# A change to a kernel

A Trainium2 kernel in raw Bass. Each change is traced through the code before it is run; then its result is given, and at the end why.

## The inputs

From the reference program:

~~~python
kernel_name = 'mk_gps_d1_gnn_r8_e88e23'
~~~

The reference program's inputs, by name, type and shape:

~~~text
x: float32 [6250, 256]
src: int32 [100000]
dst: int32 [100000]
L0_gnn_W1: float32 [256, 256]
L0_gnn_att_src1: float32 [4, 64]
L0_gnn_att_dst1: float32 [4, 64]
L0_gnn_b1: float32 [256]
L0_gnn_W2: float32 [256, 256]
L0_gnn_att_src2: float32 [4, 64]
L0_gnn_att_dst2: float32 [4, 64]
L0_gnn_b2: float32 [256]
L0_mix_Wqkv: float32 [1536, 256]
L0_mix_Wout: float32 [256, 512]
L0_mix_bout: float32 [256]
L0_ffn_gate_w: float32 [256, 16]
L0_ffn_gate_b: float32 [16]
L0_ffn_w1: float32 [16, 256, 512]
L0_ffn_b1: float32 [16, 512]
L0_ffn_w2: float32 [16, 512, 256]
L0_ffn_b2: float32 [16, 256]
L0_ffn_gamma: float32 [256]
L0_ffn_beta: float32 [256]
~~~

## The kernel

This version passes the check below. Parts that the changes do not touch are left out, as marked.

~~~python
from contextlib import ExitStack
import numpy as np
import concourse.bass as bass
from concourse import mybir
F32 = mybir.dt.float32
BF16 = mybir.dt.bfloat16
I32 = mybir.dt.int32
U32 = mybir.dt.uint32
ALU = mybir.AluOpType
ACT = mybir.ActivationFunctionType
AX = mybir.AxisListType
ds = bass.ds
P = 128
N = 6250
E = 100000
C = 256
H = 4
CH = C // H
NT = (N + P - 1) // P
# ... lines 20 to 27 left out
GW = C + H
# ... lines 29 to 37 left out
NX = 16
# ... lines 39 to 82 left out
    skewed(eng, NT, BUFS, BUFS, 1, [(o, told(step)) for o, step in stages])
# ... lines 84 to 87 left out
def build(nc, a, out):
# ... lines 89 to 95 left out
    xf_d = scratch("xf_d", ((NT + 1) * P, GW))
    moe_d = scratch("moe_d", ((NT + 1) * P, C))
    spare_d = scratch("spare_d", (2, P, P))
    weights_in = nc.alloc_semaphore(name="weights_in")
    with ExitStack() as top:
# ... lines 101 to 119 left out
        w1 = sb("w1", [P, NX, 2, FF])
        acc = sb("acc", [P, NT + 3, GW])
        extra = acc[:, NT, 0:4 * (NT + 1)].rearrange("p (t c) -> p t c", c=4)
        with ExitStack() as gnn:
            identb = sb("identb", [P, P], BF16, gnn)
            iota = sb("iota", [P, P], BF16, gnn)
            mixM = sb("mixM", [P, 2, C], F32, gnn)
# ... lines 127 to 132 left out
            attention = (xnT_d, eps, wkvT, wq, woutT, zmix, sq, ks, vs, xnT, dotsT, mixM)
# ... lines 134 to 152 left out
            combine = (a, xnT_d, xf_d, moe_d, ident, ones, eps, mixM, hot, extra, w1, weights_in, ahead)
# ... lines 154 to 160 left out
        with ExitStack() as ffn:
            w2 = sb("w2", [P, NX, FF // P, C], F32, ffn)
            b1T = sb("b1T", [P, NX, FF // P], F32, ffn)
            stage(order, a, xf_d, ident, ones, hot, extra, token, expert_f, expert, landed, acc, w1, w1e, w2, b1T, weights_in)
            stage(experts, a, xf_d, moe_d, spare_d, ident, expert, expert_f, token, landed, w1, w1e, w2, b1T, acc, weights_in)
        stage(finish, a, moe_d, out, eps, ident, acc)
    nc.clear_and_free_semaphores([weights_in])
def prepare_edges(nc, a, srcp, ident, identb, ones, iota, eps, code, lower, upper, first_tile, passes, sem):
    with ExitStack() as ctx:
# ... lines 170 to 182 left out
        rows = sb("rows", [1, 2 * P])
# ... lines 184 to 195 left out
        s = {n: sem("e_" + n) for n in ("filled", "loaded", "stored", "consts", "steps", "turned", "rowed", "spread", "tiled", "zeroed")}
# ... lines 197 to 200 left out
        def _(sp):
            sp.dma_start(srcp[0:E].rearrange("(p f) -> p f", p=P // 4), a["src"].rearrange("(p f) -> p f", p=P // 4)).then_inc(s["stored"], 16)
            sp.wait_ge(s["filled"], 3)
            sp.dma_start(srcp[E:NC * CE].rearrange("(p t) -> p t", t=KT), zero_i[0:P - REST, :]).then_inc(s["stored"], 16)
# ... lines 205 to 208 left out
            sp.wait_ge(s["stored"], 32)
# ... lines 210 to 220 left out
        def _(dve):
# ... lines 222 to 239 left out
            dve.wait_ge(s["turned"], 1)
            chain.link(dve.tensor_copy(rows[:], ps[0:1, 0:2 * P]))
            chain.link(dve.tensor_copy(rows_i[:], rows[:, 0:P]))
            chain.link(dve.tensor_scalar(start_i[:], rows_i[:], P - 1, None, ALU.bitwise_and))
            chain.link(dve.tensor_copy(spread_row[:, 0, :], rows[:, 0:NC]))
            dve.tensor_copy(spread_row[:, 1, :], start_i[:, 0:NC]).then_inc(s["rowed"], 1)
            chain.link(dve.tensor_scalar(first_tile[:], rows_i[:, 0:NC], 7, None, ALU.arith_shift_right))
            chain.link(dve.tensor_tensor(span[:], rows[:, P:2 * P], rows[:, 0:P], ALU.subtract))
# ... lines 248 to 254 left out
            chain.link(dve.tensor_tensor(due[:, 0:NC], rows[:, 0:NC], due[:, 0:NC], ALU.subtract))
# ... lines 256 to 272 left out
        def _(pe):
# ... lines 274 to 276 left out
            pe.transpose(ps[0:1, P:2 * P], ends[:, 1:2], ident[:]).then_inc(s["turned"], 1)
            pe.wait_ge(s["rowed"], 1)
            pe.matmul(ps2[:, 0:2 * NC], ones[0:1, :], spread_row[:].rearrange("o a k -> o (a k)"), start=True, stop=True).then_inc(s["spread"], 1)
def project_inputs(nc, a, xnT_d, table, ident, eps, acc, dtab, dotsT, wkvT, wq, woutT, wext1, sem):
    with ExitStack() as ctx:
# ... lines 282 to 301 left out
        loaded, steps, turned, moved = sem("i_loaded"), sem("i_steps"), sem("i_turned"), sem("i_moved")
# ... lines 303 to 316 left out
        def _(dve):
# ... lines 318 to 325 left out
            for g in range(6):
                dve.wait_ge(turned, g + 1)
# ... lines 328 to 339 left out
        def _(pe):
            pe.wait_ge(loaded, 144)
            for g in range(6):
# ... lines 343 to 350 left out
                ins.then_inc(turned, 1)
        first_block.close()
        s = {n: sem("i_" + n) for n in ("x_in0", "x_in1", "x_in2", "x_in3", "xT_out0", "xT_out1", "xT_out2", "xT_out3", "xT_ps", "xT", "h_ps", "h_out",
                                        "h_stored", "stats", "root", "xn", "first", "norm", "tick")}
        block2 = ctx.enter_context(nc.Block())
        @block2.sync
        def _(sp):
            def load(i, q):
# ... lines 359 to 362 left out
            tiles(sp, (0, load))
# ... lines 364 to 371 left out
        def _(dve):
            first, norm = Chain(dve, s["first"]), Chain(dve, s["norm"])
            def stats(i, q):
# ... lines 375 to 377 left out
                dve.bn_aggr(mv[:, q % 2, :], st[:, q % 2, :]).then_inc(s["stats"], 1)
            def normalise(i, q):
                norm.at(i)
                dve.wait_ge(s["root"], i + 1)
# ... lines 382 to 385 left out
            tiles(dve, (1, normalise), (0, stats))
        @block2.scalar
        def _(act):
            def project(i, q):
# ... lines 390 to 392 left out
            def root(i, q):
                act.wait_ge(s["stats"], i + 1)
                act.activation(rs[:, q % 2, 0:1], mv[:, q % 2, 1:2], ACT.Sqrt, bias=eps[:, 0:1]).then_inc(s["root"], 1)
            def turned(i, q):
# ... lines 397 to 403 left out
            tiles(act, (0, root), (1, turned), (1, store_x), (2, project))
# ... lines 405 to 407 left out
        def _(pe):
            def project(i, q):
# ... lines 410 to 415 left out
            def turn(i, q):
# ... lines 417 to 422 left out
            tiles(pe, (1, turn), (2, project))
# ... lines 424 to 434 left out
def bounds(nc, layer, ident, ones, acc, dtab, own, peak, parts, wide, sem):
    with ExitStack() as ctx:
# ... lines 437 to 447 left out
        s = {n: sem(f"bd{layer}_{n}") for n in ("steps", "ends", "turned", "diagonal", "spread")}
        block = ctx.enter_context(nc.Block())
        @block.vector
        def _(dve):
# ... lines 452 to 458 left out
            dve.wait_ge(s["turned"], 1)
# ... lines 460 to 474 left out
        def _(pe):
            pe.wait_ge(s["ends"], 1)
            pe.transpose(ps[0:2 * H, 0:P], ends[:], ident[:]).then_inc(s["turned"], 1)
# ... lines 478 to 482 left out
def maxima(nc, layer, srcp, table, ident, identb, iota, own, peak, parts, wide, windows, sem):
    with ExitStack() as ctx:
# ... lines 485 to 508 left out
        s = {n: sem(f"m{layer}_{n}") for n in ("idx_in", "dwin", "g_in", "pass", "hot", "turned", "hotT", "targets", "placed", "placedT",
                                               "read", "steps", "ends", "tick")}
        block = ctx.enter_context(nc.Block())
        def passes_over(eng, begin, step, end=None):
            rounds = eng.value_load(passes[0:1, 0:1], min_val=1, max_val=NT + 1)
            with eng.Fori(0, rounds) as r:
# ... lines 515 to 538 left out
        def _(dve):
            chain = Chain(dve, s["steps"])
            STEPS = 10
            def step(g, c):
# ... lines 543 to 549 left out
                dve.wait_ge(s["targets"], g + 1)
# ... lines 551 to 586 left out
        def _(act):
            def step(g, c):
                act.wait_ge(s["turned"], g + 1)
# ... lines 590 to 593 left out
        def _(pe):
            def step(g, c):
# ... lines 596 to 598 left out
                ins.then_inc(s["turned"], 1)
# ... lines 600 to 603 left out
                ins.then_inc(s["targets"], 1)
# ... lines 605 to 611 left out
def gat_edges(nc, layer, srcp, table, identb, iota, acc, own, peak, parts, windows, attention, last, sem):
    with ExitStack() as ctx:
# ... lines 614 to 634 left out
        if attention:
            xnT_d, eps, wkvT, wq, woutT, zmix, sq, ks, vs, xnT, dotsT, mixM = attention
            a, table_out, ident, dtab, wext, scratch = last
# ... lines 638 to 646 left out
        else:
            a, xnT_d, xf_d, moe_d, ident, ones, eps, mixM, pair_hot, extra, w1, weights_in, scratch = last
# ... lines 649 to 659 left out
            hidden, xf, xfT, beta, gate = part(C), part(C), part(C), part(C), part(2 * NX).rearrange("p (k e) -> p k e", k=2)
# ... lines 661 to 671 left out
        names = ["idx_in0", "idx_in1", "idx_in2", "idx_in3", "g_in0", "g_in1", "g_in2", "g_in3", "hot", "turned", "hotT", "hotf", "targets", "dwin", "own", "own_weights",
                 "own_terms", "target_read", "logits", "weights", "scaled", "added", "acc", "pass", "dests", "dest_steps", "vsteps", "logit_steps", "tick",
                 "nears", "constants", "rden", "hidden", "fin_turned", "end"]
        if attention:
            names += ["xn_in0", "xn_in1", "keys_ps", "values_ps", "squared", "kvsum", "kvroot", "ks", "vs", "dots", "key",
                      "relu", "projected", "out", "stored"]
        else:
            names += ["x_in0", "x_in1", "mixed", "halves", "moments", "yb", "root", "inverse", "scale", "xf", "stored", "xfT", "gated",
# ... lines 680 to 684 left out
        def chunks(eng, begin, end, *stages):
            rounds = eng.value_load(passes[0:1, 0:1], min_val=1, max_val=NT + 1)
            with eng.Fori(0, rounds) as r:
                def told(step):
                    return lambda c, k, u: step(r * NC + c, c, k, k % 2, r * len(range(k, NC, SLOTS)) + u)
                def tile_of(step):
                    def even(c, k, u):
                        if k % 2 == 0:
                            b = k // 2
                            step(r * NT + (u * TURN + b), u * TURN + b, b, r * len(range(b, NT, TURN)) + u)
                    return even
                begin(r)
                skewed(eng, NC, SLOTS, 2, 2, [(o, tile_of(step) if by_tile else told(step)) for o, step, *by_tile in stages])
                end(r)
            return rounds
        def nothing(r):
            pass
        def new_pass(eng):
            return lambda r: hold(eng, s["pass"], r * 2 + 2, s["tick"])
        def new_dest(eng):
            return lambda r: hold(eng, s["dests"], r + 1, s["tick"])
        def both_new(eng):
            def begin(r):
                new_pass(eng)(r)
                new_dest(eng)(r)
            return begin
        def dest_of(eng, i):
            return eng.value_load(dest[0:1, ds(i, 1)], min_val=0, max_val=NT + 2)
        @block.sync
        def _(sp):
            def load(g, c, q, par, use):
                sp.wait_ge(s["logits"], g + 1)
                sp.dma_start(idx[:, q, :], srcp[ds(c * CE, CE)].rearrange("(p t) -> p t", t=KT)).then_inc(s[f"idx_in{q}"], 16)
            sp.sem_inc(s["stored"], PER_STORE)
            if attention:
                for kc in range(2):
                    sp.dma_start(bias[:, kc:kc + 1], a["L0_gnn_b1"][kc * P:(kc + 1) * P].rearrange("(p o) -> p o", o=1)).then_inc(s["constants"], 16)
                def load_x(t, i, b, use):
# ... lines 723 to 733 stand in the diff
                sp.dma_start(beta, a["L0_ffn_beta"].rearrange("(o c) -> o c", o=1).to_broadcast([P, C])).then_inc(s["constants"], 16)
                sp.dma_start(gate, a["L0_ffn_gate_w"].rearrange("(k p) e -> p k e", p=P)).then_inc(s["constants"], 16)
                sp.dma_start(gbias, a["L0_ffn_gate_b"].rearrange("(o e) -> o e", o=1).to_broadcast([P, NX])).then_inc(s["constants"], 16)
                def load_x(t, i, b, use):
                    n = rows_of(i)
# ... lines 739 to 749 stand in the diff
            hold(sp, s["stored"], rounds * (PER_STORE * NT) + PER_STORE, s["tick"])
        @block.gpsimd
        def _(pool):
            steps = Chain(pool, s["dest_steps"])
            def dests():
                pool.tensor_scalar(dest[:], iota[0:1, 0:NT], behind[:, 0:1], float(NT + 2), ALU.add, ALU.min).then_inc(s["dests"], 1)
            def gather(g, c, q, par, use):
                pool.wait_ge(s[f"idx_in{q}"], 16 * use + 16)
                hold(pool, s["added"], g + 1, s["tick"])
                for k in range(KT):
                    pool.indirect_dma_start(out=G[:, q, k, :], out_offset=None, in_=table,
                                            in_offset=bass.IndirectOffsetOnAxis(ap=idx[:, q, k:k + 1], axis=0)).then_inc(s[f"g_in{q}"], 16)
            def next_dests(r):
                hold(pool, s["stored"], r * (PER_STORE * NT) + PER_STORE * (NT + 1), s["tick"])
                pool.tensor_scalar(behind[:], behind[:], -SPREAD, None, ALU.add).then_inc(s["dest_steps"], 1)
                hold(pool, s["dest_steps"], r + 2, s["tick"])
                dests()
            if not attention:
                pool.iota(number_i[:], pattern=[[1, NX]], base=0, channel_multiplier=0).then_inc(s["number"], 1)
            steps.link(pool.tensor_scalar(behind[:], passes[:], -1.0, SPREAD, ALU.add, ALU.mult))
            dests()
            chunks(pool, nothing, next_dests, (0, gather))
        @block.vector
        def _(dve):
            dve.sem_inc(s["logits"], SLOTS)
            dve.sem_inc(s["target_read"], 1)
            dve.sem_inc(s["acc"], 4)
            dve.tensor_copy(code_r[:], code[:]).then_inc(s["pass"], 1)
            dve.tensor_copy(window_tile[:], first_tile[:]).then_inc(s["pass"], 1)
            dve.tensor_tensor(own[:], own[:], peak[:], ALU.subtract).then_inc(s["own"], 1)
            dve.wait_ge(s["own_weights"], 1)
            for h in range(H):
                f = acc[:, 0:NT, h * CH:(h + 1) * CH]
                dve.tensor_tensor(f, f, acc[:, 0:NT, C + h:C + h + 1].to_broadcast([P, NT, CH]), ALU.mult).then_inc(s["own_terms"], 1)
            dve.wait_ge(s["own_terms"], H)
            chain, nears = Chain(dve, s["vsteps"]), Chain(dve, s["nears"])
            nears.link(dve.tensor_scalar(closing[:], passes[:], -SPREAD, NT + 2 * SPREAD, ALU.mult, ALU.add))
            STEPS = 1
            logit = Chain(dve, s["logit_steps"])
            target, maximum = (both[:].rearrange("p (k g) h -> p k g h", g=2)[:, :, g, :] for g in range(2))
            def one_hot(g, c, q, par, use):
                for k in range(KT):
                    dve.tensor_scalar(hot[:, par, k, :], iota[:], code_r[:, ds(c * KT + k, 1)], None, ALU.is_equal).then_inc(s["hot"], 1)
# ... lines 793 to 799 stand in the diff
                dve.wait_ge(s["target_read"], g + 2)
                dve.wait_ge(s[f"g_in{q}"], 16 * KT * use + 16 * KT)
# ... lines 802 to 807 stand in the diff
                dve.tensor_tensor(f, f, w, ALU.mult).then_inc(s["scaled"], 1)
            def gain(g, c, q, par, use):
                first = dve.value_load(window_tile[0:1, ds(c, 1)], min_val=0, max_val=NT)
                dve.wait_ge(s["added"], g + 1 + SLOTS)
                for half_of, mask in enumerate((lower, upper)):
                    dve.wait_ge(s["acc"], g * 2 + 4)
                    into = acc[:, ds(first + half_of, 1), :].rearrange("p o f -> p (o f)")
                    dve.scalar_tensor_tensor(into, psA[:, par, 0:GW], mask[:, ds(c, 1)], into, ALU.mult, ALU.add).then_inc(s["acc"], 1)
            def denominators(t, i, b, use):
                dve.wait_ge(s["hidden"], t + 1)
                if attention:
                    dve.wait_ge(s["out"], t * 2 + 2)
                hold(dve, s["acc"], t * 4 + (8 if isinstance(i, int) and i == NT - 1 else 10), s["tick"])
                d = dest_of(dve, i)
                dve.reciprocal(rden[:], acc[:, ds(d, 1), C:GW].rearrange("p o h -> p (o h)")).then_inc(s["rden"], 1)
            def next_pass(r):
                dve.wait_ge(s["acc"], r * (2 * NC) + 2 * NC + 4)
                dve.tensor_scalar(code_r[:], code_r[:], -SPREAD, None, ALU.add).then_inc(s["pass"], 1)
                nears.at(r * 3 + 1)
                nears.link(dve.tensor_scalar(window_tile[:], window_tile[:], 1.0, closing[:, 0:1], ALU.add, ALU.max))
                nears.link(dve.tensor_scalar(closing[:], closing[:], SPREAD, None, ALU.add))
                nears.link(dve.tensor_scalar(window_tile[:], window_tile[:], NT, None, ALU.min))
                dve.sem_inc(s["pass"], 1)
            if attention:
                def sums(t, i, b, use):
                    dve.wait_ge(s["squared"], t + 1)
                    dve.tensor_reduce(ss[:, 0, :], sq.rearrange("p a (g d) -> p (a g) d", d=MD), AX.X, ALU.add).then_inc(s["kvsum"], 1)
                def keys(t, i, b, use):
                    key.at(t * 2)
                    dve.wait_ge(s["kvroot"], t + 1)
                    key.link(dve.reciprocal(ss[:, 2, :], ss[:, 1, :]))
                    key.link(dve.tensor_tensor(rkv[:], ss[:, 2, 0:MH], ss[:, 2, MH:2 * MH], ALU.mult))
                    dve.wait_ge(s["dots"], t + TURN)
                    dve.tensor_tensor(ks.rearrange("p (g d) -> p g d", d=MD), psKV[:, 0, :].rearrange("p (g d) -> p g d", d=MD),
                                      rkv[:].rearrange("p (g d) -> p g d", d=1).to_broadcast([P, MH, MD]), ALU.mult).then_inc(s["ks"], 1)
# ... lines 843 to 849 stand in the diff
                        dve.tensor_scalar(dotsT[h * MD:(h + 1) * MD, hp, h * MD:(h + 1) * MD], psM[h * MD:(h + 1) * MD, hp * P + h * MD:hp * P + (h + 1) * MD],
                                          1.0 / N, None, ALU.mult).then_inc(s["end"], 1)
                dve.wait_ge(s["end"], 9)
                dve.tensor_copy(zmix.rearrange("p k f -> p (k f)"), psKV[:].rearrange("p a f -> p (a f)")).then_inc(s["end"], 1)
                dve.wait_ge(s["end"], 11)
                dve.tensor_copy(mixM[:].rearrange("p k f -> p (k f)"), psM[:, 0:2 * C])
            else:
                steps = Chain(dve, s["end"])
                def stats(t, i, b, use):
                    hold(dve, s["mixed"], t + 1 + TURN, s["tick"])
                    dve.bn_stats(st, psY[:, 0:C]).then_inc(s["halves"], 1)
                    hold(dve, s["halves"], t + 1, s["tick"])
                    dve.bn_aggr(mv, st).then_inc(s["moments"], 1)
                def with_beta(t, i, b, use):
                    d = dest_of(dve, i)
                    dve.wait_ge(s["yb"], t + 1)
                    dve.tensor_tensor(acc[:, ds(d, 1), 0:C].rearrange("p o f -> p (o f)"), psY[:, 0:C], beta, ALU.add).then_inc(s["yb"], 1)
                def scales(t, i, b, use):
                    dve.wait_ge(s["root"], t + 1)
                    dve.reciprocal(rs[:, 1:2], rs[:, 0:1]).then_inc(s["inverse"], 1)
                    dve.wait_ge(s["inverse"], t + 1)
                    dve.scalar_tensor_tensor(rs[:, 2:3], mv[:, 0:1], -1.0, rs[:, 1:2], ALU.mult, ALU.mult).then_inc(s["scale"], 1)
                dve.wait_ge(s["number"], 1)
                steps.link(dve.tensor_copy(number[:], number_i[:]))
# ... lines 874 to 880 stand in the diff
                for k in range(2):
                    l = masked if k else logits
                    h = pair_hot[:, :, k, :]
                    steps.link(dve.tensor_reduce(top[:, :, k], l, AX.X, ALU.max))
                    steps.link(dve.tensor_tensor(h, l, top[:, :, k:k + 1].to_broadcast([P, NT, NX]), ALU.not_equal))
                    steps.link(dve.scalar_tensor_tensor(h, h, float(NX), wide, ALU.mult, ALU.add))
                    steps.link(dve.tensor_reduce(which[:, :, k], h, AX.X, ALU.min))
                    steps.link(dve.tensor_tensor(h, wide, which[:, :, k:k + 1].to_broadcast([P, NT, NX]), ALU.is_equal))
                    if k == 0:
                        steps.link(dve.scalar_tensor_tensor(masked, h, -3e38, logits, ALU.mult, ALU.add))
                dve.tensor_tensor(gap[:], top[:, :, 1], top[:, :, 0], ALU.subtract).then_inc(s["gap"], 1)
                dve.wait_ge(s["exp"], 1)
                steps.link(dve.tensor_scalar(one[:], gap[:], 1.0, None, ALU.add))
                steps.link(dve.reciprocal(one[:], one[:]))
                steps.link(dve.tensor_tensor(extra[:, 0:NT, 0], one[:], gap[:], ALU.mult))
                dve.tensor_tensor(extra[:, 0:NT, 1], one[:], extra[:, 0:NT, 0], ALU.subtract)
                dve.tensor_copy(extra[:, 0:NT, 2], which[:, :, 0])
                dve.memset(extra[:, 0:NT, 3], 0.0)
                dve.memset(extra[:, NT, :], 0.0)
        @block.scalar
        def _(act):
            act.sem_inc(s["hotT"], 1)
            act.sem_inc(s["hidden"], 1)
            act.wait_ge(s["own"], 1)
            act.activation(acc[:, 0:NT, C:GW], own[:, 0:NT, :], ACT.Exp).then_inc(s["own_weights"], 1)
            def floats(g, c, q, par, use):
                act.wait_ge(s["hot"], g * KT + KT)
                act.wait_ge(s["added"], g + 1)
                act.activation(hotf[:, q, :, :], hot[:, par, :, :], ACT.Copy).then_inc(s["hotf"], 1)
            def turned(g, c, q, par, use):
                act.wait_ge(s["turned"], g + 1)
                act.activation(hotT[:, par, :, :], psT[:], ACT.Copy).then_inc(s["hotT"], 1)
            def exps(g, c, q, par, use):
                act.wait_ge(s["logits"], g + 1 + SLOTS)
                act.activation(G[:, q, :, C:GW], t[:], ACT.Exp).then_inc(s["weights"], 1)
                act.activation(psW[:, 0:KT * H].rearrange("p (k h) -> p k h", h=H), t[:], ACT.Exp).then_inc(s["weights"], 1)
            def divide(t, i, b, use):
                d = dest_of(act, i)
                act.wait_ge(s["rden"], t + 1)
                if not attention:
                    act.wait_ge(s["yb"], t + 1)
                act.wait_ge(s["fin_turned" if attention else "mixed"], t + (1 if attention else TURN))
                for h in range(H):
                    ins = act.activation(hidden[:, h * CH:(h + 1) * CH], acc[:, ds(d, 1), h * CH:(h + 1) * CH].rearrange("p o f -> p (o f)"), ACT.Copy, scale=rden[:, h:h + 1])
                ins.then_inc(s["hidden"], 1)
            if attention:
                def squares(t, i, b, use):
                    act.wait_ge(s["keys_ps"], t + 1 + TURN)
                    act.wait_ge(s["values_ps"], t + 1 + TURN)
                    act.wait_ge(s["kvsum"], t + 1)
                    act.activation(sq, psKV[:], ACT.Square).then_inc(s["squared"], 1)
                    act.wait_ge(s["dots"], t + 1)
                    act.activation(vs[b], psKV[:, 1, :], ACT.Copy).then_inc(s["vs"], 1)
                def roots(t, i, b, use):
                    act.wait_ge(s["kvsum"], t + 2)
                    act.activation(ss[:, 1, :], ss[:, 0, :], ACT.Sqrt, bias=eps[:, 0:1], scale=1.0 / MD).then_inc(s["kvroot"], 1)
                def relu(t, i, b, use):
                    act.wait_ge(s["fin_turned"], t + 2)
                    act.wait_ge(s["projected"], t + 1)
                    for kc in range(2):
                        ins = act.activation(hidT[:, kc, :], psF[:, kc * P:(kc + 1) * P], ACT.Relu, bias=bias[:, kc:kc + 1])
                    ins.then_inc(s["relu"], 1)
                def copies(t, i, b, use):
                    d = dest_of(act, i)
                    act.wait_ge(s["projected"], t + 2)
                    act.wait_ge(s["stored"], t * 16 + 16)
# ... lines 947 to 956 stand in the diff
                def root(t, i, b, use):
                    act.wait_ge(s["moments"], t + 1)
                    act.activation(rs[:, 0:1], mv[:, 1:2], ACT.Sqrt, bias=eps[:, 0:1]).then_inc(s["root"], 1)
                def normalise(t, i, b, use):
                    act.wait_ge(s["scale"], t + 1)
                    act.wait_ge(s["fin_turned"], t + 1)
                    act.wait_ge(s["stored"], t * 32 + 32)
                    act.activation(xf, psY[:, 0:C], ACT.Identity, bias=rs[:, 2:3], scale=rs[:, 1:2]).then_inc(s["xf"], 1)
                def xf_turned(t, i, b, use):
                    act.wait_ge(s["fin_turned"], t + 2)
                    act.wait_ge(s["gated"], t + 1)
                    act.activation(xfT, psX[:, 0:2 * P], ACT.Copy).then_inc(s["xfT"], 1)
# ... lines 969 to 978 stand in the diff
        def _(pe):
            pe.sem_inc(s["added"], SLOTS)
            pe.sem_inc(s["fin_turned"], 1)
            def targets(g, c, q, par, use):
                pe.wait_ge(s["dwin"], g + 1)
                pe.wait_ge(s["hotT"], g + 2)
                pe.wait_ge(s["target_read"], g + 1)
                if attention and later(c, 1):
                    pe.wait_ge(s["scaled"], g)
                for k in range(KT):
                    ins = pe.matmul(psD[:, 2 * k:2 * k + 2, :, :].rearrange("p g c h -> p (g c h)"), hotT[:, par, k, :], dwin[:, par, :], start=True, stop=True)
                ins.then_inc(s["targets"], 1)
            def turn(g, c, q, par, use):
                pe.wait_ge(s["hot"], g * KT + KT)
                pe.wait_ge(s["hotT"], g + 1)
                for k in range(KT):
                    ins = pe.transpose(psT[:, k, :], hot[:, par, k, :], identb[:])
                ins.then_inc(s["turned"], 1)
            def add(g, c, q, par, use):
                pe.wait_ge(s["hotf"], g + 1)
                pe.wait_ge(s["scaled"], g + 1)
                pe.wait_ge(s["acc"], g * 2 + 2)
                for k in range(KT):
                    ins = pe.matmul(psA[:, par, 0:GW], hotf[:, q, k, :], G[:, q, k, :], start=(k == 0), stop=(k == KT - 1))
                ins.then_inc(s["added"], 1)
            if attention:
                def values(t, i, b, use):
                    pe.wait_ge(s[f"xn_in{b}"], 16 * use + 16)
                    pe.wait_ge(s["vs"], t + 1)
                    for kc in range(2):
                        ins = pe.matmul(psKV[:, 1, :], xnT[b][:, kc * P:(kc + 1) * P], wkvT[:, kc, 1, :], start=(kc == 0), stop=(kc == 1))
                    ins.then_inc(s["values_ps"], 1)
                def keys(t, i, b, use):
                    pe.wait_ge(s["ks"], t + 1)
                    for kc in range(2):
                        ins = pe.matmul(psKV[:, 0, :], xnT[b][:, kc * P:(kc + 1) * P], wkvT[:, kc, 0, :], start=(kc == 0), stop=(kc == 1))
                    ins.then_inc(s["keys_ps"], 1)
                def dots(t, i, b, use):
                    pe.wait_ge(s["ks"], t + 2)
                    pe.wait_ge(s["vs"], t + 2)
                    r = rows_of(i)
                    for hp in range(4):
                        ins = pe.matmul(psM[:, hp * P:(hp + 1) * P], vs[b][0:r, hp * P:(hp + 1) * P], ks[0:r, hp * P:(hp + 1) * P],
                                        start=(not later(i, 1) and hp == 0), stop=(r == LAST), skip_group_check=True)
                    ins.then_inc(s["dots"], 1)
                def fin_turn(t, i, b, use):
                    pe.wait_ge(s["hidden"], t + 2)
                    pe.wait_ge(s["out"], t * 2 + 4)
                    for kc in range(2):
                        ins = pe.transpose(psF[:, kc * P:(kc + 1) * P], hidden[:, kc * P:(kc + 1) * P], ident[:])
                    ins.then_inc(s["fin_turned"], 1)
                def project(t, i, b, use):
                    pe.wait_ge(s["relu"], t + 1)
                    for kc in range(2):
                        ins = pe.matmul(psF[:, 0:HW], hidT[:, kc, :], wext[:, kc, :], start=(kc == 0), stop=(kc == 1))
                    ins.then_inc(s["projected"], 1)
                pe.sem_inc(s["dots"], TURN)
# ... lines 1036 to 1042 stand in the diff
                ins.then_inc(s["end"], 1)
                pe.wait_ge(s["end"], 10)
                for kc in range(2):
                    for hp in range(4):
                        ins = pe.matmul(psM[:, kc * C:(kc + 1) * C], wq[:, hp, kc * P:(kc + 1) * P], zmix[:, hp, :], start=(hp == 0), stop=(hp == 3))
                ins.then_inc(s["end"], 1)
            else:
                def mix(t, i, b, use):
                    pe.wait_ge(s[f"x_in{b}"], 32 * use + 32)
                    pe.wait_ge(s["hidden"], t + 2)
                    pe.wait_ge(s["xf"], t + 1)
                    for kc in range(2):
                        pe.matmul(psY[:, 0:C], xnT[b][:, kc * P:(kc + 1) * P], mixM[:, kc, :], start=(kc == 0), stop=False)
                    pe.matmul(psY[:, 0:C], ident[:], x[b], start=False, stop=False)
                    pe.matmul(psY[:, 0:C], ones[0:1, :], bias[0:1, 0:C], start=False, stop=False)
                    pe.matmul(psY[:, 0:C], ident[:], hidden, start=False, stop=True).then_inc(s["mixed"], 1)
                def fin_turn(t, i, b, use):
                    pe.wait_ge(s["xf"], t + 2)
                    pe.wait_ge(s["xfT"], t + 1)
                    for kc in range(2):
                        ins = pe.transpose(psX[:, kc * P:(kc + 1) * P], xf[:, kc * P:(kc + 1) * P], ident[:])
                    ins.then_inc(s["fin_turned"], 1)
                def gates(t, i, b, use):
                    pe.wait_ge(s["xfT"], t + 2)
                    pe.wait_ge(s["gate_logits"], t + 1)
                    for kc in range(2):
                        ins = pe.matmul(psG[:, 0:NX], xfT[:, kc * P:(kc + 1) * P], gate[:, kc, :], start=(kc == 0), stop=(kc == 1))
                    ins.then_inc(s["gated"], 1)
                pe.sem_inc(s["mixed"], TURN)
# ... lines 1072 to 1078 stand in the diff
            return ctx.enter_context(nc.sbuf_tensor(name, shape, dt))
        GROUP = 3
        groups = [range(g, min(g + GROUP, NT)) for g in range(0, NT, GROUP)]
        rest = w1e[:].rearrange("p a k f -> p (a k f)")[:, NT * 2 * NX:]
        b1, across, before, number = rest[0:NX * FF // P, 0:P], rest[:, P:2 * P], rest[:, 2 * P:3 * P], rest[:, 3 * P:3 * P + NT]
        work = sb("order_work", [P, 4 * NT * NX])
        size = NT * NX
        rank, both = (work[:, o:o + size].rearrange("p (t e) -> p t e", e=NX) for o in (0, 3 * size))
        total, carry = (work[:, o:o + size].rearrange("p (e t) -> p e t", t=NT) for o in (size, 2 * size))
        picked = both
        slots = work[:, 0:4 * GROUP * P].rearrange("p (b m f) -> p b m f", b=2, f=P)
        places = work[:, 4 * GROUP * P:4 * GROUP * (P + XT)].rearrange("p (b m f) -> p b m f", b=2, f=XT)
        none, found = work[:, 0:XT], work[:, XT:2 * XT]
        prev = sb("xprev", [P, NX])
        count = sb("xcount", [P, NX])
        count_i = sb("xcount_i", [P, NX], I32)
        ntiles = sb("ntiles", [P, NX])
        upto = sb("upto", [P, NX])
        columns = sb("xcolumns", [NX, 2])
        before_i = sb("xbefore_i", [1, XT], I32)
        earlier, idle = acc[0:1, NT + 1, 0:XT], acc[0:1, NT + 1, XT:2 * XT]
        past = sb("past", [NX, XT])
        first = sb("xfirst", [P, NX])
        row = work[:, size:size + 2 * NT].rearrange("p (t k) -> p t k", k=2)
        row_i = sb("row_i", [P, NT, 2], I32)
        part_i = sb("part_i", [P, NT, 2], I32)
        listed = 4 * GROUP * (P + XT)
        slot, tile = (work[:, listed + 2 * NT * k:listed + 2 * NT * (k + 1)].rearrange("p (t k) -> p t k", k=2) for k in range(2))
        number_i = sb("onumber_i", [P, NT], I32)
        across_i = sb("across_i", [P, P], I32)
        spare = sb("ospare", [P, 1])
        ps = [ctx.enter_context(nc.psum_tensor(f"ops{n}", [P, 512], F32)) for n in range(4)]
        psL = ctx.enter_context(nc.psum_tensor("opsL", [P, 512], F32))
        psB = ctx.enter_context(nc.psum_tensor("opsB", [P, 512], F32))
        psE = ctx.enter_context(nc.psum_tensor("opsE", [P, 512], F32))
        s = {n: sem("o_" + n) for n in ("consts", "steps", "both", "ranked", "pads", "slots", "places", "tokens", "listed", "b1", "b1T", "extra",
                                        "upto", "column", "past", "owner")}
        block = ctx.enter_context(nc.Block())
# ... lines 1117 to 1119 left out
        def _(sp):
            sp.dma_start(xf_d.rearrange("(t p) c -> p t c", p=P)[:, :, C:GW], extra).then_inc(s["extra"], 16)
# ... lines 1122 to 1235 left out
def experts(nc, a, xf_d, moe_d, spare_d, ident, expert, expert_f, token, landed, w1, w1e, w2, b1T, acc, weights_in, sem):
    with ExitStack() as ctx:
# ... lines 1238 to 1251 left out
        s = {n: sem("x_" + n) for n in ("x0", "x1", "x2", "x3", "turned", "xT", "w1e", "hid_ps", "hidT", "o_ps", "o", "b2_0", "b2_1", "scaled", "summed0", "summed1", "source", "target", "share", "tick")}
# ... lines 1253 to 1268 left out
        def _(act):
            def turned(j, q):
                act.wait_ge(s["turned"], j + 1)
# ... lines 1272 to 1285 left out
            pairs(act, (0, weights), (0, turned), (3, scale))
        @block.vector
        def _(dve):
# ... lines 1289 to 1294 left out
            def relu(j, q):
# ... lines 1296 to 1302 left out
            def number(j, q):
                if later(j, BUFS):
                    hold(dve, s["turned"], j - BUFS + 1, s["tick"])
# ... lines 1306 to 1317 left out
            pairs(dve, (0, number), (6, number_again), (6, result), (3, shares), (4, relu))
        @block.tensor
        def _(pe):
            def turn(j, q):
# ... lines 1322 to 1326 left out
                ins.then_inc(s["turned"], 1)
# ... lines 1328 to 1346 left out
            pairs(pe, (0, turn), (3, down), (1, up))
        @block.gpsimd
        def _(pool):
            def gather(j, q):
                hold(pool, s["source"], j + 1, s["tick"])
                pool.indirect_dma_start(out=x[:, q, :], out_offset=None, in_=xf_d,
                                        in_offset=bass.IndirectOffsetOnAxis(ap=source[:, q:q + 1], axis=0)).then_inc(s[f"x{q}"], 16)
            def add(j, q):
# ... lines 1355 to 1359 left out
                pool.indirect_dma_start(out=moe_d, out_offset=bass.IndirectOffsetOnAxis(ap=target[:, q % 2:q % 2 + 1], axis=0),
# ... lines 1361 to 1366 left out
def finish(nc, a, moe_d, out, eps, ident, acc, sem):
    with ExitStack() as ctx:
# ... lines 1369 to 1380 left out
        s = {n: sem("f_" + n) for n in ("loaded", "halves", "stats", "root", "reciprocal", "centred", "inverse", "summed", "o", "tick")}
# ... lines 1382 to 1388 left out
        def _(sp):
            sp.dma_start(gamma[:], a["L0_ffn_gamma"].rearrange("(o e) -> o e", o=1).to_broadcast([P, C])).then_inc(s["loaded"], 16)
            def load(i, q):
                if later(i, DEEP):
                    sp.wait_ge(s["centred"], i - DEEP + 1)
                sp.dma_start(moe[:, q, :], moe_d[ds(i * P, P), :]).then_inc(s[f"moe{q}"], 16)
            deep(sp, (0, load))
        @block.gpsimd
        def _(pool):
            def store(i, q):
                r = rows_of(i)
                pool.wait_ge(s["o"], i + 1)
                pool.dma_start(out[ds(i * P, r), :], o[0:r, q, :]).then_inc(s[f"out{q}"], 16)
            deep(pool, (0, store))
# ... lines 1403 to 1405 left out
        def _(act):
            def root(i, q):
                act.wait_ge(s["stats"], i + 1)
                act.activation(rs[:, q % BUFS, 0:1], mv[:, q % BUFS, 1:2], ACT.Sqrt, bias=eps[:, 0:1]).then_inc(s["root"], 1)
# ... lines 1410 to 1419 left out
            deep(act, (4, copy), (1, root), (2, invert))
        @block.vector
        def _(dve):
            def stats(i, q):
                dve.wait_ge(s[f"moe{q}"], (i - q) * 2 + 16)
                dve.bn_stats(st[:, q % BUFS, :], moe[:, q, :]).then_inc(s["halves"], 1)
            def moments(i, q):
                if later(i, BUFS):
                    dve.wait_ge(s["root"], i - BUFS + 1)
                    dve.wait_ge(s["centred"], i - BUFS + 1)
                hold(dve, s["halves"], i + 1, s["tick"])
                dve.bn_aggr(mv[:, q % BUFS, :], st[:, q % BUFS, :]).then_inc(s["stats"], 1)
            def centre(i, q):
                dve.wait_ge(s["stats"], i + 1)
# ... lines 1434 to 1436 left out
            def invert(i, q):
                dve.wait_ge(s["root"], i + 1)
# ... lines 1439 to 1442 left out
            deep(dve, (1, moments), (0, stats), (2, invert), (2, centre))
# ... lines 1444 to 1471 left out
~~~

## The check

Each version is built for the chip and then run in the instruction-level simulator with its race detector on. The run must end, and the outputs must be finite and agree with the reference within bounds. A version can fail by a data race, a semaphore race, a deadlock, NaN or inf, wrong values, a read of memory that it has not written, or a refusal by the build. The simulator fills memory that was never written with NaN and refuses most reads of bytes that still belong to an earlier tile.

## Change 1, to the kernel above

~~~diff
--- before.py
+++ after.py
@@ -723,11 +723,7 @@
                     sp.wait_ge(s["values_ps"], t + 1)
                     sp.wait_ge(s["keys_ps"], t + 1)
                     sp.dma_start(xnT[b], xnT_d[ds(i, 1), :, :].rearrange("o p f -> (o p) f")).then_inc(s[f"xn_in{b}"], 16)
-                def store(t, i, b, use):
-                    d = dest_of(sp, i)
-                    sp.wait_ge(s["out"], t * 2 + 6)
-                    sp.dma_start(table_out[ds(i * P, P), :], acc[:, ds(d, 1), :].rearrange("p o f -> p (o f)")).then_inc(s["stored"], 16)
-                rounds = chunks(sp, both_new(sp), nothing, (0, load), (0, load_x, True), (8, store, True))
+                rounds = chunks(sp, nothing, nothing, (0, load), (1, load_x, True))
             else:
                 sp.dma_start(bias[0:1, 0:C], a["L0_gnn_b2"].rearrange("(o c) -> o c", o=1)).then_inc(s["constants"], 16)
                 sp.dma_start(bias[0:1, C:2 * C], a["L0_mix_bout"].rearrange("(o c) -> o c", o=1)).then_inc(s["constants"], 16)
@@ -739,11 +735,8 @@
                     sp.wait_ge(s["mixed"], t + 1)
                     sp.dma_start(x[b][0:n, :], a["x"][ds(i * P, n), :]).then_inc(s[f"x_in{b}"], 16)
                     sp.dma_start(xnT[b], xnT_d[ds(i, 1), :, :].rearrange("o p f -> (o p) f")).then_inc(s[f"x_in{b}"], 16)
-                def store(t, i, b, use):
-                    sp.wait_ge(s["xf"], t + 2)
-                    sp.dma_start(xf_d[ds(i * P, P), 0:C], xf).then_inc(s["stored"], 16)
-                    sp.dma_start(moe_d[ds(i * P, P), :], xf).then_inc(s["stored"], 16)
-                rounds = chunks(sp, both_new(sp), nothing, (0, load), (3, load_x, True), (8, store, True))
+                rounds = chunks(sp, nothing, nothing, (0, load), (6, load_x, True))
+                sp.wait_ge(s["xf"], 2)
                 for rows in (xf_d, moe_d):
                     sp.dma_start(rows[NT * P:(NT + 1) * P, 0:C], xf).then_inc(s["constants"], 16)
                 sp.wait_ge(s["constants"], 112)
@@ -793,7 +786,7 @@
                 tile = dve.value_load(window_tile[0:1, ds(c, 1)], min_val=0, max_val=NT)
                 chain.at(g * STEPS)
                 blend(dve, chain, dwin[:, par, :], half[:, par, :], parts, tile, lower[:, ds(c, 1)], upper[:, ds(c, 1)]).then_inc(s["dwin"], 1)
-            def weigh(g, c, q, par, use):
+            def edge_logits(g, c, q, par, use):
                 logit.at(g * 2)
                 dve.wait_ge(s["targets"], g + 1)
                 dve.tensor_reduce(both[:], (psD if attention else psD[:]).rearrange("p k c h -> p k h c"), AX.X, ALU.add).then_inc(s["target_read"], 1)
@@ -802,6 +795,7 @@
                 logit.link(dve.tensor_tensor(z[:], target, G[:, q, :, C:GW], ALU.add))
                 logit.link(dve.scalar_tensor_tensor(z[:], z[:], SLOPE, z[:], ALU.mult, ALU.max))
                 dve.tensor_tensor(t[:], z[:], maximum, ALU.subtract).then_inc(s["logits"], 1)
+            def edge_scale(g, c, q, par, use):
                 dve.wait_ge(s["weights"], g * 2 + 2)
                 f = G[:, q, :, 0:C].rearrange("p k (h c) -> p k h c", h=H)
                 w = psW[:, 0:KT * H].rearrange("p (k h c) -> p k h c", k=KT, c=1).to_broadcast([P, KT, H, CH])
@@ -843,7 +837,7 @@
                 key = Chain(dve, s["key"])
                 dve.sem_inc(s["kvsum"], 1)
                 dve.sem_inc(s["ks"], 1)
-                rounds = chunks(dve, both_new(dve), next_pass, (0, one_hot), (4, keys, True), (1, weigh), (2, gain), (4, denominators, True), (3, sums, True))
+                rounds = chunks(dve, both_new(dve), next_pass, (1, edge_logits), (0, one_hot), (6, keys, True), (1, edge_scale), (3, gain), (5, denominators, True), (5, sums, True))
                 hold(dve, s["dots"], rounds * NT + TURN, s["tick"])
                 for hp in range(4):
                     for h in range(2):
@@ -874,7 +868,7 @@
                 dve.wait_ge(s["constants"], 80)
                 dve.tensor_tensor(bias[0:1, 0:C], bias[0:1, 0:C], bias[0:1, C:2 * C], ALU.add).then_inc(s["bias"], 1)
                 dve.memset(acc[:, NT + 2, :], 4.0).then_inc(s["yb"], 1)
-                rounds = chunks(dve, both_new(dve), next_pass, (0, one_hot), (7, scales, True), (1, weigh), (2, gain), (4, denominators, True), (6, stats, True), (6, with_beta, True))
+                rounds = chunks(dve, both_new(dve), next_pass, (1, edge_logits), (0, one_hot), (8, scales, True), (1, edge_scale), (3, gain), (5, denominators, True), (7, stats, True), (7, with_beta, True))
                 hold(dve, s["gate_logits"], rounds * NT + 1, s["tick"])
                 steps.link(dve.tensor_tensor(logits, logits, gbias.rearrange("p (t e) -> p t e", t=1).to_broadcast([P, NT, NX]), ALU.add))
                 wide = number[:].rearrange("p (t e) -> p t e", t=1).to_broadcast([P, NT, NX])
@@ -947,10 +941,14 @@
                     act.wait_ge(s["hidden"], t + (2 if isinstance(i, int) and i == NT - 1 else 3))
                     act.activation(acc[:, ds(d, 1), :].rearrange("p o f -> p (o f)"), psF[:, 0:GW], ACT.Copy).then_inc(s["out"], 1)
                     act.activation(dtab[:, ds(d, 1), :].rearrange("p o f -> p (o f)"), psF[:, GW:HW], ACT.Copy).then_inc(s["out"], 1)
+                def store(t, i, b, use):
+                    d = dest_of(act, i)
+                    act.wait_ge(s["out"], t * 2 + 6)
+                    act.dma_start(table_out[ds(i * P, P), :], acc[:, ds(d, 1), :].rearrange("p o f -> p (o f)")).then_inc(s["stored"], 16)
                 act.sem_inc(s["vs"], 1)
                 act.sem_inc(s["out"], 4)
                 act.wait_ge(s["constants"], 32)
-                chunks(act, new_dest(act), nothing, (4, roots, True), (5, divide, True), (0, floats), (0, turned), (3, squares, True), (1, exps), (6, relu, True), (7, copies, True))
+                chunks(act, new_dest(act), nothing, (9, store, True), (6, roots, True), (1, exps), (0, floats), (0, turned), (6, divide, True), (5, squares, True), (7, relu, True), (8, copies, True))
             else:
                 for e in range(0, NX - 4, 4):
                     act.dma_start(w1[:, e:e + 4, :, :], a["L0_ffn_w1"][e:e + 4].rearrange("e (k p) f -> p e k f", p=P)).then_inc(weights_in, 16)
@@ -969,10 +967,14 @@
                 def gates(t, i, b, use):
                     act.wait_ge(s["gated"], t + 2)
                     act.activation(logits[:, ds(i, 1), :].rearrange("p o f -> p (o f)"), psG[:, 0:NX], ACT.Copy).then_inc(s["gate_logits"], 1)
+                def store(t, i, b, use):
+                    act.wait_ge(s["xf"], t + 2)
+                    act.dma_start(xf_d[ds(i * P, P), 0:C], xf).then_inc(s["stored"], 16)
+                    act.dma_start(moe_d[ds(i * P, P), :], xf).then_inc(s["stored"], 16)
                 act.sem_inc(s["xf"], 1)
                 act.sem_inc(s["xfT"], 1)
                 act.sem_inc(s["gate_logits"], 1)
-                chunks(act, new_dest(act), nothing, (7, root, True), (11, gates, True), (9, xf_turned, True), (5, divide, True), (0, floats), (0, turned), (1, exps), (7, normalise, True))
+                chunks(act, new_dest(act), nothing, (9, store, True), (8, root, True), (1, exps), (0, floats), (0, turned), (12, gates, True), (10, xf_turned, True), (6, divide, True), (8, normalise, True))
                 act.wait_ge(s["gap"], 1)
                 act.activation(gap[:], gap[:], ACT.Exp).then_inc(s["exp"], 1)
         @block.tensor
@@ -1036,7 +1038,7 @@
                 pe.sem_inc(s["values_ps"], TURN)
                 pe.sem_inc(s["keys_ps"], TURN)
                 pe.sem_inc(s["projected"], 1)
-                chunks(pe, nothing, nothing, (5, dots, True), (1, targets), (0, turn), (7, project, True), (6, fin_turn, True), (2, add), (1, values, True), (2, keys, True))
+                chunks(pe, nothing, nothing, (1, targets), (8, project, True), (0, turn), (7, fin_turn, True), (7, dots, True), (2, add), (3, values, True), (4, keys, True))
                 pe.wait_ge(s["end"], 8)
                 for hp in range(4):
                     ins = pe.matmul(psKV[:, hp // 2, (hp % 2) * C:(hp % 2 + 1) * C], dotsT[:, hp, :], woutT[:, hp, :], start=True, stop=True)
@@ -1072,7 +1074,7 @@
                 pe.sem_inc(s["gated"], 1)
                 pe.wait_ge(s["constants"], 80)
                 pe.wait_ge(s["bias"], 1)
-                chunks(pe, nothing, nothing, (8, fin_turn, True), (6, mix, True), (10, gates, True), (1, targets), (0, turn), (2, add))
+                chunks(pe, nothing, nothing, (1, targets), (7, mix, True), (11, gates, True), (0, turn), (9, fin_turn, True), (2, add))
 def order(nc, a, xf_d, ident, ones, hot, extra, token, expert_f, expert, landed, acc, w1, w1e, w2, b1T, weights_in, sem):
     with ExitStack() as ctx:
         def sb(name, shape, dt=F32):
~~~

### Trace

1. Hunks in diff order.
 - SP, attention: `store` removed, `both_new(sp)` becomes `nothing`, `load_x` moves from offset 0 to 1.
 - SP, else: `store` removed, `load_x` moves from 3 to 6, and `sp.wait_ge(s["xf"], 2)` is added before the two DMAs that copy `xf` into the pad rows of `xf_d` and `moe_d`.
 - DVE: `weigh` is split into `edge_logits` and `edge_scale` (`t`, `z`, `both`, `psW`, `G`).
 - DVE attention list: `edge_logits` goes first, keys 6, gain 3, denominators 5, sums 5.
 - DVE else list: scales 8, gain 3, denominators 5, stats and with_beta 7.
 - ACT attention: `store` added as an ACT DMA at 9 (`acc`, `table_out`, `stored`), other offsets later.
 - ACT else: `store` of `xf` at 9, other offsets later.
 - PE attention and else lists: new order and offsets.

2. Index facts. `tile_of` acts when `k % 2 == 0` with `b = k // 2`. The semaphores `idx_in0..3` give four slots, so TURN is 2 and tile t belongs to chunk 2t. A tile stage at offset o therefore runs at step 2t+o. NT = ceil(6250/128) = 49. The body of `skewed` is left out; its printed use implies that each step runs the stages in list order.

3. SP attention: does dropping `both_new(sp)` lose an order? `load` reads `srcp[ds(c * CE, CE)]` and `load_x` reads `xnT_d[ds(i, 1)]`; neither depends on `dest` or the pass. `load` waits `logits` at g+1 with SLOTS = 4 seeded, so edge_logits(g-4) is done, and that stage waited for the gathers that read the idx slot. The reader of `dest` moved to ACT, which begins with `new_dest(act)`. Pool rewrites `dest` only after `hold(pool, s["stored"], ...)` covers every store of the pass. Closed.

4. The split of `weigh`: can `t` or `psW` be overwritten early? edge_logits(g+1) runs one step after edge_scale(g), which waited `weights` at 2g+2, so both exps have read `t`. exps(g+1) waits `logits`, whose increment follows edge_scale(g) on the DVE queue, which the Trainium skill (PSUM) calls strict FIFO. one_hot(g), which reuses `hot[:, par]`, now follows edge_logits(g-1), whose chain targets(g-1) needs hotT at g+1, hence turned(g-1) behind floats(g-2). That is stronger than before. Closed.

5. Attention cycles, steps in numbers for tile t.
 - values at 2t+3 needs vs(t-1), from squares at 2t+3 on ACT. That waits keys_ps(t-1) from step 2t+2 and follows exps, floats and turned, which need only targets and turn, both earlier than values on PE at that step.
 - keys on PE at 2t+4 needs DVE keys(t-1) at 2t+4, which needs roots(t-1) at 2t+4, which needs sums(t-1) at 2t+3.
 - DVE keys(t) at 2t+6 waits `dots` t+2, which is dots(t-1) at 2t+5.
 - denominators(t) at 2t+5 holds `acc` at 4t+10; with 4 seeded that is 2t+3 chunks, up to gain(2t+2) at step 2t+5, earlier in the DVE list. For the last tile it is 4t+8, gain(2t+1) at 2t+4.
 - divide 2t+6, fin_turn 2t+7, relu 2t+7, project 2t+8, copies 2t+8: each wait points to the same or an earlier step with no return edge.
 No cycle appears in the printed waits.

6. Attention store on ACT: is it issued before its data exist? `act.wait_ge(s["out"], t * 2 + 6)` with 4 seeded means copies(t) has finished both writes. copies(t+1) waits `stored` at 16(t+1)+16, which with the seeded 16 is store(t). For t=0: out 6 is reached after copies(0). For t=48: out 102 = 4 + 98. Store at step 2t+9 precedes copies(t+1) at 2t+10. DMA from ACT is legal per the Trainium skill (DMA page, HWDGE from SP or ACT). Closed.

7. Else-branch cycles.
 - mix(t) at 2t+7 needs divide(t) at 2t+6 and normalise(t-1) at 2t+6.
 - normalise(t-1) needs scales(t-1) at 2t+6, fin_turn(t-2) at 2t+5 and store(t-2) at 2t+5.
 - stats(t) at 2t+7 needs mix(t) at 2t+7, which stands before `turn` on PE and waits on nothing of DVE's step 2t+7.
 - fin_turn(t) 2t+9, xf_turned(t) 2t+10, gates PE 2t+11, gates ACT 2t+12 run forward.
 - with_beta(t) and normalise(t) both read psY's bank: normalise waits `scale`, from scales(t), later on DVE than with_beta(t). No collision.

8. Tile stores of `xf` on ACT: store(t) waits `xf` at t+2 (1 seeded), so normalise(t) is done. normalise(t+1) waits `stored` at 32(t+1)+32 with PER_STORE seeded, so both DMAs of store(t) have finished. Closed for these DMAs.

9. The pad-row DMAs: `sp.wait_ge(s["xf"], 2)` followed by `sp.dma_start(rows[NT * P:(NT + 1) * P, 0:C], xf).then_inc(s["constants"], 16)`. What keeps ACT from rewriting `xf` meanwhile? The value 2 is the seed plus normalise(0), so a first write exists, but SP arrives far past that. Before the change SP's own last `store` waited `xf` at t+2 with t the last tile, so these DMAs followed the final normalise. That wait left SP along with the block.

10. Where SP stands at that line, one round: its last tile stage is load_x(48), waiting `mixed` at 49. PE seeds TURN = 2, so 47 mixes are done: mix(0..46). mix(46) waited `xf` at 47, seed plus 46, so normalise(0..45) is done. normalise(46), (47) and (48) still have to write `xf`. SP's `load` waits concern only the edge chunks. The x_in DMAs of load_x are not awaited by SP.

11. Does ACT wait for the pad DMAs? `normalise` waits `scale`, `fin_turned` and `stored`; the pad DMAs raise `constants`, which no printed ACT wait in this branch covers during the loop. `sp.wait_ge(s["constants"], 112)` blocks SP only (5 DMAs, 80, plus 32). So the DMA reads of `xf` and the ACT writes of normalise(46..48) are ordered in neither direction. With further rounds the final three tiles behave alike.

12. Would the values be harmed? Any finite row appears enough for padding, since earlier the last tile's `xf` went there; wrong values are doubtful. The unordered read and write of the same SBUF bytes remains on every schedule, and the race detector is on.

13. Weighing: the attention layer, which runs first, shows no fault in its printed waits. No deadlock was found in the second layer. The pad-row read of `xf` after a wait of 2 has no closing line. The forecast is a data race on `xf` between SP's DMAs and ACT's normalise.

Verdict before the run: it fails with a data race (chance of passing: 6 in 100).

### Result

The version failed with a data race.

~~~text
RaceCondition: Single-core race (core 0)
WRITE(w1) without proper synchronization with prior op READ(w1) that updates g1_constants to 112, but this WRITE only waited on g1_constants >= 80 since its last clear or decrement (32 increments before that are not counted). The prior op is SDMA packets on HWDGE queue of SP (qSPDynamicHW) engines 0,1,2,3,4,5,6,7,8,9,10,11,12,13,14,15 (#415 on engine 0).
Prior Instruction I-7778 :  SP DMACopy out=[dt.float32@moe_d_set+1605632:[[256, 128], [1, 256]]] in=[dt.float32@w1_set+13568:[[16384, 128], [1, 256]]] queue=qSPDynamicHW mode=Copy oob_is_err=True cce_op=AluOpType.bypass single_packet=False ant_dge_precooked=True  update:S[g1_constants]+=16
Current Instruction I-11775 : ACT Activation wait:S[g1_stored]>=R[Activation_tmp_11772] out=[dt.float32@w1_set+13568:[[16384, 128], [1, 256]]] in=[dt.float32@psY_1_set:[[512, 128], [1, 256]], dt.float32@w1_set+15690:[[16384, 128], [1, 1]], dt.float32@w1_set+15689:[[16384, 128], [1, 1]], 0] func=ActivationFunctionType.Identity  update:S[g1_xf]++1
~~~

## Trying a fix

Steps 9 to 11 found this fault. `w1_set+13568` is `xf`; I-7778 is the `moe_d` pad-row read, I-11775 the `normalise` write. `g1_constants` 112 and 80 are the read's count and ACT's last wait. SP needs the final `xf` count, `rounds * NT + 1`.

~~~diff
--- before.py
+++ after.py
@@ -737,5 +737,5 @@
                     sp.dma_start(xnT[b], xnT_d[ds(i, 1), :, :].rearrange("o p f -> (o p) f")).then_inc(s[f"x_in{b}"], 16)
                 rounds = chunks(sp, nothing, nothing, (0, load), (6, load_x, True))
-                sp.wait_ge(s["xf"], 2)
+                hold(sp, s["xf"], rounds * NT + 1, s["tick"])
                 for rows in (xf_d, moe_d):
                     sp.dma_start(rows[NT * P:(NT + 1) * P, 0:C], xf).then_inc(s["constants"], 16)
~~~

The seed of 1 plus one increment per `normalise` makes `rounds * NT + 1` the last value of `xf`, so no later write meets either pad DMA. No `normalise` waits for those DMAs, so no cycle follows. `hold` takes the same form with `rounds` for `gate_logits` on DVE and for `stored` on SP. The remaining risk is a fault in the reordered stages that the first message hid; passing is likelier. Chance of passing: 85 in 100.

The patched version passed the check.

The pass confirms the diagnosis: SP now reads `xf` only after the last `normalise`. The patch cures the fault for the check (not run on a chip) and gives up only the pad copies' overlap with the last tiles. That the patched wait holds SP for the given count is read from the printed uses of `hold`, because its definition is left out. The phrase "ACT's last wait" in the text before the patch is wrong: in this layer the printed waits at 80 are on DVE and PE, such as `pe.wait_ge(s["constants"], 80)`; ACT likely has the count through them.

## Why change 1 failed

A semaphore wait orders a DMA's read only after the writes that its count covers. A later compute write to the same bytes must be ordered after the DMA's completion, directly or through other waits, or the DMA must be ordered after the last write. SP's `store` supplied the second order through `sp.wait_ge(s["xf"], t + 2)`; on ACT the same line no longer holds SP back.

On a chip. Only the checker objects to this; by the code and the pages no harm to the result on a chip follows (not run).

The trace in hindsight. The forecast was right, by the real cause: steps 9 to 11 decided it and hold. Step 12's doubt about wrong values was not tested, since the race stopped the run first. Step 1's "other offsets later" is too broad: on ACT `exps`, `floats` and `turned` keep offsets 1, 0 and 0 in both layers. Step 5's "need only targets and turn" leaves out that `floats` also waits on `hot` and `added`, and that `exps` waits on `logits`. TURN = 2 and the list order inside `skewed` are inferred from printed use, because their definitions are left out. Step 3 closed the removal of `both_new(sp)`, and the patched version passed without restoring it.

To carry over. When a store moves to another engine, check which later DMAs on the old engine relied on its wait, and whether the buffer's next writer is otherwise ordered after those DMAs, for example by a wait on the semaphore that they raise.
